# A change to a kernel

A Trainium2 kernel in Tile. Each change is traced through the code before it is run; then its result is given, and at the end why.

## The inputs

From the reference program:

~~~python
kernel_name = 'mk_macaron_d2_jaxref_r8_5292e3'
~~~

The reference program's inputs, by name, type and shape:

~~~text
L0_attn_x: float32 [2, 512, 512]
L0_attn_norm_w: float32 [512]
L0_attn_in_proj_w: float32 [18560, 512]
L0_attn_conv_w: float32 [10240, 4]
L0_attn_conv_b: float32 [10240]
L0_attn_dt_bias: float32 [128]
L0_attn_A_log: float32 [128]
L0_attn_Dp: float32 [128]
L0_attn_gnorm_w: float32 [8192]
L0_attn_out_proj_w: float32 [512, 8192]
L0_ffn_w1: int32 [5504, 64]
L0_ffn_s1: float32 [11008]
L0_ffn_w2: int32 [5504, 64]
L0_ffn_s2: float32 [11008]
L0_ffn_w3: int32 [5504, 64]
L0_ffn_s3: float32 [11008]
L1_attn_Wq: float32 [512, 512]
L1_attn_Wk: float32 [128, 512]
L1_attn_Wv: float32 [128, 512]
L1_attn_Wo: float32 [512, 512]
L1_ffn_Wq: float32 [64, 512]
L1_ffn_Wr: float32 [48, 64]
L1_ffn_aux_keys: float32 [128, 64]
L1_ffn_aux_values: float32 [128, 512]
L1_ffn_Wvd: float32 [32, 512]
L1_ffn_Wvu: float32 [512, 32]
L1_ffn_Wu1: float32 [128, 512]
L1_ffn_bu1: float32 [128]
L1_ffn_Wu2: float32 [1, 128]
L1_ffn_bu2: float32 [1]
L1_ffn_gate_w1: float32 []
L1_ffn_gate_bias: float32 []
L1_ffn_log_rel: float32 [128]
~~~

## The kernel

This version passes the check below. Parts that the changes do not touch are left out, as marked.

~~~python
from contextlib import ExitStack, contextmanager
import numpy as np
import concourse.bacc as bacc
import concourse.bass as bass
import concourse.tile as tile
from concourse import mybir
from concourse.bass_utils import run_bass_kernel_spmd as run_spmd
F32 = mybir.dt.float32
BF16 = mybir.dt.bfloat16
F32R = mybir.dt.float32r
I32 = mybir.dt.int32
AF = mybir.ActivationFunctionType
ALU = mybir.AluOpType
AX = mybir.AxisListType
P = 128
NB, S, D = 2, 512, 512
NT = NB * S // P
NC = S // P
KD = D // P
# ... lines 20 to 22 left out
def hidden_tiles():
    kinds = [list(range(i, HID // 32, 4)) for i in range(4)]
    tiles = [(k[4 * i : 4 * i + 4], [(n, 0, P)]) for n, k in enumerate(kinds) for i in range(2)]
    for n in range(3):
        rest = kinds[n][8:]
        if n < 2:
            tiles.append((rest + kinds[3][8 + n : 9 + n], [(n, 0, 96), (3, 96, P)]))
        else:
            tiles.append((rest + [HID // 32], [(n, 0, P)]))
    return tiles
HIDDEN = hidden_tiles()
NH, HP, NG = 128, 64, 8
PAIRS = NH // NG // 2
NPT = NH // 2
OT_HID, OT_B, OT_C, OT_DT = NPT, 2 * NPT, 2 * NPT + NG, 2 * NPT + 2 * NG
AH, AKV, HD = 32, 8, 16
BOT, RDIM, NSLOT, VB = 64, 48, 128, 32
BIG = 1e30
class Step:
    def __init__(self, g, b, q):
        self.g, self.b, self.q = g, b, q
        self.ct = g * PAIRS + q
        self.h0 = 2 * self.ct
        self.n = f"{self.ct}_{b}"
# ... lines 47 to 52 stand in the diff
        nc = self.nc
        self.const = ctx.enter_context(tc.tile_pool(name="const", bufs=1))
        self.xpool = ctx.enter_context(tc.tile_pool(name="xpool", bufs=1))
        self.dram = ctx.enter_context(
            tc.tile_pool(name="scratch", bufs=1, space=bass.MemoryType.DRAM)
        )
        masks = self.const.tile([P, 4, P], F32, name="masks")
        nc.sync.dma_start(out=masks, in_=a["masks"])
        self.ident = masks[:, 0, :]
        self.upper = masks[:, 1, :]
        self.below = masks[:, 2, :]
        self.ones = masks[:, 3, :]
        self.eps = self.const.tile([P, 2], F32, name="eps")
        nc.vector.memset(self.eps[:, 0:1], EPS)
        nc.vector.memset(self.eps[:, 1:2], 4.0 * EPS)
        self.npool = ctx.enter_context(tc.tile_pool(name="npool", bufs=1))
        self.x = [
            self.xpool.tile([P, D], F32, name=f"x{t}", tag=f"x{t}") for t in range(NT)
        ]
        self.normed = None
        self.load(0)
# ... lines 74 to 77 left out
    def ssm_const(self):
        with (
            self.tc.tile_pool(name="ssm_const", bufs=1) as pool,
            self.tc.tile_pool(name="early", bufs=1) as self.early,
        ):
            self.sc = pool
            self.small = pool.tile([P, 80 * 5 + 2 * NPT + KD], F32, name="small")
            self.later = pool.tile([P, S], F32, name="later")
            self.bias = pool.tile([P, 2, NH], F32, name="bias")
            yield
    @contextmanager
    def weights(self, name, w, w2):
        with (
            self.tc.tile_pool(name=f"w_{name}", bufs=w) as self.wpool,
            self.tc.tile_pool(name=f"w2_{name}", bufs=w2) as self.w2pool,
# ... lines 93 to 95 left out
    def banks(self, name, **tags):
        with ExitStack() as ctx:
            self.psum = {
                tag: ctx.enter_context(
                    self.tc.tile_pool(name=f"{name}_{tag}", bufs=n, space=bass.MemoryType.PSUM)
                )
                for tag, n in tags.items()
            }
            yield
    def ps(self, tag, shape, name):
        if tag not in self.psum:
            tag = "s"
        return self.psum[tag].tile(shape, F32, tag=tag, name=name)
    def w(self, src, name):
        t = self.wpool.tile([P, KD, P], F32, tag="w", name=name)
        self.nc.sync.dma_start(out=t, in_=src)
        return t
    def w2(self, src, name):
# ... lines 114 to 128 stand in the diff
            nc.vector.bn_aggr(out=mv[:, t, :], in_=st)
        def root(t, to):
            nc.scalar.activation(
                rstd[:, t:to], mv[:, t:to, 1], AF.Sqrt, bias=self.eps[:, 0:1]
            )
        def centre(t):
            r = rstd[:, t : t + 1]
            h = pool.tile([P, D], F32, tag="h", name=f"h_{tag}{t}", bufs=3)
            nc.vector.tensor_scalar(
                out=h, in0=self.x[t], scalar1=mv[:, t, 0:1], scalar2=r,
                op0=ALU.subtract, op1=ALU.mult,
            )
            done[t] = h if each is None else each(t, h)
        def start(t):
            stats(t)
            root(t, t + 1)
            r = rstd[:, t : t + 1]
            nc.vector.reciprocal(r, r)
            centre(t)
        def over(t, to):
            nc.vector.reciprocal(rstd[:, t:to], rstd[:, t:to])
        self.norm_steps = stats, root, over, centre
        def turn(t, bank="tr"):
            h = done.pop(t)
            pt = self.ps(bank, [P, KD, P], f"hps_{tag}{t}")
# ... lines 154 to 159 stand in the diff
            else:
                nc.vector.tensor_tensor(
                    out=dst, in0=pt, in1=gain.unsqueeze(2).to_broadcast([P, KD, P]), op=ALU.mult
                )
        return hT, start, turn
    def norm(self, tag, each=None, gain=None):
        hT, start, turn = self.norm_parts(tag, each, gain)
# ... lines 167 to 186 stand in the diff
            self.nc.vector.tensor_scalar(
                out=out,
                in0=in_,
                scalar1=28,
                scalar2=28,
                op0=ALU.logical_shift_left,
                op1=ALU.arith_shift_right,
            )
        else:
            self.nc.vector.tensor_scalar(
                out=out, in0=in_, scalar1=4, scalar2=None, op0=ALU.arith_shift_right
            )
    def unpack_in(self, pool, which, ht):
# ... lines 200 to 203 left out
        sc = pool.tile([P, KD, P], F32, tag="sc", name=f"sc{which}_{ht}", bufs=3)
        for half in range(2):
            rows = slice(half * 64, half * 64 + 64)
            nc.sync.dma_start(out=wi[rows], in_=q)
            nc.sync.dma_start(out=sc[rows], in_=s[half].partition_broadcast(64))
        wt = self.wpool.tile([P, KD, P], F32, tag="w", name=f"w{which}_{ht}")
        for half in range(2):
            rows = slice(half * 64, half * 64 + 64)
            self.nibble(wi[rows], wi[rows], half == 1)
        nc.vector.tensor_tensor(out=wt, in0=wi, in1=sc, op=ALU.mult)
        return wt
    def unpack_out(self, pool, ht):
        nc = self.nc
        wi = pool.tile([P, D], I32, tag="wi", name=f"wi2_{ht}", bufs=3)
        sc = pool.tile([P, D], F32, tag="sc", name=f"sc2_{ht}", bufs=3)
        nc.sync.dma_start(out=wi, in_=self.a["q2"][ht])
        for qd in range(4):
            rows = slice(qd * 32, qd * 32 + 32)
            nc.sync.dma_start(
                out=sc[rows], in_=self.a["s2"][ht, qd].partition_broadcast(32)
# ... lines 224 to 230 left out
        wt = self.w2pool.tile([P, D], F32, tag="w2", name=f"w2_{ht}")
        nc.vector.tensor_tensor(out=wt, in0=wi, in1=sc, op=ALU.mult)
        return wt
    def ffn_norm(self, n):
        hT, _, turn = self.norm_parts(f"f{n}")
        return hT, self.norm_steps, turn
    def ffn(self, n, then=None, during=None):
# ... lines 238 to 242 left out
        def weight(which, ht):
            if first:
                t = (
                    self.unpack_out(pool, ht)
                    if which == 2
                    else self.unpack_in(pool, which, ht)
                )
                keep = self.dram.tile(
                    list(t.shape), F32, name=f"keep{which}_{ht}", tag=f"k{which}_{ht}"
                )
                keeps.append((keep, t))
                self.kept[which, ht] = keep
                return t
            load = self.w2 if which == 2 else self.w
            return load(self.kept[which, ht], f"wk{which}_{ht}")
# ... lines 258 to 263 left out
        def product(dst, w, x, start=True, stop=True):
            for k in range(2):
                nc.tensor.matmul(
                    dst, lhsT=w[:, k, :], rhs=x[:, k, :],
                    start=start and k == 0, stop=stop and k == 1, skip_group_check=True,
                )
        def sums(ht):
# ... lines 271 to 284 left out
        def banks(b, *tags):
            return tuple(self.ps(tag, [P, S], f"f{i}{n}_{b}") for i, tag in enumerate(tags))
# ... lines 287 to 292 left out
        def gated(g, a):
            th = self.early.tile([P, S], F32, tag="th", name="th", bufs=2)
# ... lines 295 to 298 left out
        def begin(ht):
            w1, w3, s, u = ws[ht]
            g = act[ht]
            x, r2, r7 = st[ht] = tuple(
                self.ps(tag, [P, S], f"f{tag}{n}_{ht}") for tag in ("mm", "dd", "y")
# ... lines 304 to 310 left out
        def middle(ht):
            w1, w3, s, v = ws[ht]
            x, r2, r7 = st[ht]
# ... lines 314 to 332 left out
        with tc.tile_pool(name=f"ffn{n}", bufs=2) as pool, self.in_order():
# ... lines 334 to 345 left out
            hT, steps, turn = self.normed or self.ffn_norm(n)
            stats, root, over, centre = steps
# ... lines 348 to 410 left out
            parts = then() if then is not None else None
            if parts is not None:
                hT, start, turn = parts
            for t in range(NT):
                b, c = divmod(t, NC)
                po = self.ps("mm", [P, D], f"fo{n}_{t}")
                for ht in range(NHT):
                    nc.tensor.matmul(
                        po, lhsT=act[ht][:, b, c * P : (c + 1) * P], rhs=w2[ht],
# ... lines 420 to 432 left out
    def in_order(self):
        E = mybir.EngineType
        return self.tc.manual_schedule(engines={E.PE, E.DVE, E.Activation, E.Pool})
    def ssm(self, hT, start, turn):
        tc, nc = self.tc, self.nc
        self.hT, self.turn = hT, turn
# ... lines 439 to 448 left out
    def ssm_norm(self):
# ... lines 450 to 460 left out
        def each(t, h):
# ... lines 462 to 470 left out
    def dt_z(self, b):
        nc, (z, e, o) = self.nc, self.zeo
        bs = slice(b * NC, (b + 1) * NC)
        pz = self.ps("y", [P, NC, NH], f"pz{b}")
# ... lines 475 to 488 left out
    def dt_log(self, b):
        nc = self.nc
        bs = slice(b * NC, (b + 1) * NC)
# ... lines 492 to 497 left out
    def dt_rest(self, b):
        nc = self.nc
        bs = slice(b * NC, (b + 1) * NC)
# ... lines 501 to 511 left out
    def decay(self, b, name, tag):
        nc = self.nc
        bs = slice(b * NC, (b + 1) * NC)
# ... lines 515 to 521 left out
    def row(self, b, i, tag):
# ... lines 523 to 525 left out
        pt = self.ps(tag, [P, NC, P], f"rt{i}_{b}")
# ... lines 527 to 583 left out
    def first_tap(self, p, ct, name):
        w = self.convw[:, ct, :]
        acc = self.early.tile([P, S], F32, tag="acc", name=f"acc_{name}", bufs=2)
        self.nc.scalar.activation(acc, p, AF.Identity, bias=w[:, 4:5], scale=w[:, 3:4])
        return p, w, acc, name
    def conv_taps(self, p, w, acc, name):
# ... lines 590 to 594 left out
        th = self.early.tile([P, S], F32, tag="th", name=f"th_{name}", bufs=2)
# ... lines 596 to 613 left out
            sh["th" + name] = self.conv_taps(*c)
# ... lines 615 to 622 left out
    def group_bt(self, g, b):
        nc, sh = self.nc, self.sh[g, b]
        pt = self.ps("tr", [P, NC, P], f"bt{g}_{b}")
# ... lines 626 to 629 left out
    def group_cb(self, g, b):
        nc, sh = self.nc, self.sh[g, b]
        pc = self.ps("tr", [P, NC, P], f"cb{g}_{b}")
        for c in range(NC):
            cs = slice(c * P, (c + 1) * P)
# ... lines 635 to 669 left out
            self.po = [self.ps("po", [P, D], f"po{p2.n}_{c}") for c in range(NC)]
# ... lines 671 to 675 left out
    def period(self, n):
        nc, sp, a = self.nc, self.sp, self.a
        at = lambda i: self.steps[i] if 0 <= i < len(self.steps) else None
# ... lines 679 to 748 left out
        for one in late:
# ... lines 750 to 752 left out
        if p2 is not None:
            if n != len(self.steps):
                self.gather(p2)
            if p2.q == PAIRS - 1:
                pr = self.ps("tr", [P, NC], f"pr{p2.n}")
# ... lines 758 to 772 left out
        if cur is not None:
            if n > 0:
                nc.scalar.activation(cur.M[1], cur.M[1], AF.Exp)
            th = self.conv_taps(*conv)
# ... lines 777 to 789 left out
        elif p2 is not None and p2.q == PAIRS - 1:
            for half in range(2):
                add = self.early.tile([P, 2, D], F32, tag="ez"[half], name=f"add{p2.n}_{half}", bufs=1)
# ... lines 793 to 797 left out
        if p1 is not None:
            py = self.ps("y", [P, S], f"py{p1.n}")
            for c in range(NC):
                cs = slice(c * P, (c + 1) * P)
                for i in range(2):
                    ch = slice(i * HP, (i + 1) * HP)
                    nc.tensor.matmul(
                        py[ch, cs], lhsT=hc[:, c, ch],
# ... lines 806 to 808 left out
            for c in range(1, NC):
                cs = slice(c * P, (c + 1) * P)
                for i in range(2):
                    ch = slice(i * HP, (i + 1) * HP)
                    nc.tensor.matmul(
                        py[ch, cs], lhsT=st[:, c - 1, ch],
                        rhs=p1.Cs[:, i, cs.start - P : cs.stop - P],
# ... lines 816 to 818 left out
            nc.vector.scalar_tensor_tensor(
                out=p1.yg, in0=p1.hid, scalar=self.skip[:, p1.ct : p1.ct + 1], in1=py,
                op0=ALU.mult, op1=ALU.add,
# ... lines 822 to 826 left out
            else:
                sq = sp.tile([P, S], F32, tag="sq", name=f"sq{p1.n}", bufs=1)
                nc.scalar.activation(sq, p1.yg, AF.Square)
                nc.gpsimd.tensor_tensor(out=self.ssum, in0=self.ssum, in1=sq, op=ALU.add)
# ... lines 831 to 835 left out
        for one in late:
            one[2]()
        if n == len(self.steps):
            centre(2)
            turn(0)
            turn(1, "mm")
            centre(3)
        elif n == len(self.steps) + 1:
            self.normed[2](2, "dd")
            self.normed[2](3, "mm")
        elif n >= len(self.steps) - NC:
            if n == len(self.steps) - NC:
                self.normed = self.ffn_norm(1)
            self.normed[1][0](n - len(self.steps) + NC)
        self.setup_later(n)
        if cur is not None:
            if n:
                cur.pg = self.project(self.gw[cur.ct], b, f"pg{cur.n}")
            cur.pt = self.ps("tr", [P, NC, P], f"ht{cur.n}")
            for c in range(NC):
                nc.tensor.transpose(
# ... lines 857 to 862 stand in the diff
            ("m_wq", [P, KD, BOT]), ("m_wr", [BOT, RDIM]), ("m_keys", [BOT, NSLOT]),
# ... lines 864 to 870 stand in the diff
        sc = m["sc"] = pool.tile([P, 3], F32, name="m_sc")
        nc.sync.dma_start(out=sc, in_=a["m_sc"].partition_broadcast(P))
        nc.vector.tensor_scalar(out=sc, in0=sc, scalar1=0.5, scalar2=None, op0=ALU.mult)
        p = self.ps("tr", [P, S], "p_rk")
        nc.tensor.matmul(
            p[:RDIM, :NSLOT], lhsT=m["m_wr"], rhs=m["m_keys"], start=True, stop=True
        )
        m["rk"] = pool.tile([RDIM, NSLOT], F32, name="m_rk")
        nc.scalar.copy(m["rk"], p[:RDIM, :NSLOT])
        p = self.ps("tr", [P, S], "p_vd")
        for k in range(KD):
            nc.tensor.matmul(
# ... lines 883 to 889 stand in the diff
        m["slots"] = pool.tile([P, D], F32, name="m_slots")
        nc.scalar.copy(m["slots"], p)
    def memory(self, n, then=None):
        nc, m = self.nc, self.m
        with self.tc.tile_pool(name=f"mem{n}", bufs=1) as pool:
            mv2 = pool.tile([P, NT, 2], F32, name=f"mv2_{n}")
            def each(t, h):
                st = pool.tile([P, 6], F32, tag="bn2", name=f"bn2_{n}{t}", bufs=3)
                nc.vector.bn_stats(out=st, in_=h)
                nc.vector.bn_aggr(out=mv2[:, t, :], in_=st)
                nc.vector.scalar_tensor_tensor(
# ... lines 901 to 907 stand in the diff
            nc.vector.tensor_reduce(out=tot, in_=lv, axis=AX.X, op=ALU.add)
            pt = self.ps("tr", [P, 1], f"ptot{n}")
            nc.tensor.matmul(pt, lhsT=self.ones, rhs=tot, start=True, stop=True)
            nc.vector.tensor_scalar(
                out=tot, in0=pt, scalar1=1.0 / (NB * S), scalar2=1e-6, op0=ALU.mult, op1=ALU.add
            )
            nc.vector.reciprocal(tot, tot)
            u = pool.tile([P, NT], F32, name=f"u{n}")
            nc.vector.tensor_scalar(
                out=u, in0=lv, scalar1=tot, scalar2=0.5, op0=ALU.mult, op1=ALU.mult
            )
            sums = pool.tile([P, NT], F32, name=f"wsum{n}")
            learned = self.ps("y", [P, NT], f"learned{n}")
            wT = []
            for b in range(NB):
                pz = self.ps("mm", [P, S], f"pz{n}_{b}")
                for k in range(KD):
                    nc.tensor.matmul(
                        pz, lhsT=m["m_wu1"][:, k, :], rhs=hT[b][:, k, :],
# ... lines 927 to 929 left out
                nc.scalar.activation(z, pz, AF.Identity, bias=m["m_cols"][:, 0:1])
                th = pool.tile([P, S], F32, tag="zt", name=f"zt{n}_{b}", bufs=2)
                nc.vector.tensor_tensor(out=th, in0=z, in1=z, op=ALU.mult)
                nc.vector.tensor_scalar(
                    out=th, in0=th, scalar1=0.044715, scalar2=1.0, op0=ALU.mult, op1=ALU.add
                )
                nc.vector.tensor_tensor(out=th, in0=th, in1=z, op=ALU.mult)
                nc.scalar.activation(th, th, AF.Tanh, scale=float(np.sqrt(2.0 / np.pi)))
                nc.vector.scalar_tensor_tensor(
                    out=th, in0=th, scalar=1.0, in1=z, op0=ALU.add, op1=ALU.mult
                )
                for c in range(NC):
                    t = b * NC + c
                    nc.tensor.matmul(
                        learned[:, t : t + 1], lhsT=th[:, c * P : (c + 1) * P],
                        rhs=m["m_cols"][:, 1:2], start=True, stop=True,
                    )
                pq = self.ps("mm", [P, S], f"pq{n}_{b}")
                for k in range(KD):
                    nc.tensor.matmul(
                        pq[:BOT], lhsT=m["m_wq"][:, k, :], rhs=hT[b][:, k, :],
                        start=k == 0, stop=k == KD - 1,
                    )
                q = pool.tile([BOT, S], F32, tag="q", name=f"q{n}_{b}", bufs=2)
                nc.scalar.copy(q, pq[:BOT])
                pr = self.ps("mm", [P, S], f"prq{n}_{b}")
                nc.tensor.matmul(pr[:RDIM], lhsT=m["m_wr"], rhs=q, start=True, stop=True)
                rq = pool.tile([RDIM, S], F32, tag="rq", name=f"rq{n}_{b}", bufs=2)
                nc.scalar.copy(rq, pr[:RDIM])
                pw = self.ps("tr", [P, NC, P], f"pw{n}_{b}")
                for c in range(NC):
                    t = b * NC + c
                    cs = slice(c * P, (c + 1) * P)
                    ps = self.ps("dd", [P, 2, NSLOT], f"psc{n}_{t}")
                    nc.tensor.matmul(ps[:, 0, :], lhsT=rq[:, cs], rhs=m["rk"], start=True, stop=True)
# ... lines 965 to 967 left out
                    sc, at = (
# ... lines 969 to 976 left out
                    top = pool.tile([P, 8], F32, tag="top", name=f"top{n}_{t}", bufs=2)
                    rest = pool.tile([P, NSLOT], F32, tag="rest", name=f"rest{n}_{t}", bufs=2)
# ... lines 979 to 993 left out
                w = pool.tile([P, NC, P], F32, tag="wT", name=f"wT{n}_{b}", bufs=2)
# ... lines 995 to 997 left out
            nc.scalar.activation(g, learned, AF.Tanh, bias=m["sc"][:, 0:1], scale=0.25)
            nc.vector.tensor_scalar(
                out=g, in0=g, scalar1=1.0, scalar2=1.25, op0=ALU.add, op1=ALU.mult
            )
            nc.vector.tensor_tensor(out=g, in0=g, in1=u, op=ALU.add)
            for one, two, op0, op1 in (
                (0.0, 5.0, ALU.max, ALU.min),
                (0.5, 1.0 / 1.5, ALU.subtract, ALU.mult),
                (0.0, 1.0, ALU.max, ALU.min),
            ):
                nc.vector.tensor_scalar(
                    out=g, in0=g, scalar1=one, scalar2=two, op0=op0, op1=op1
                )
            nc.scalar.activation(
                g, g, AF.Tanh, bias=m["sc"][:, 2:3], scale=m["sc"][:, 1:2]
            )
            nc.vector.tensor_scalar(
                out=g, in0=g, scalar1=1.0, scalar2=0.5, op0=ALU.add, op1=ALU.mult
            )
            nc.vector.scalar_tensor_tensor(
                out=g, in0=g, scalar=0.05, in1=g, op0=ALU.is_ge, op1=ALU.mult
            )
            nc.vector.reciprocal(sums, sums)
            nc.vector.scalar_tensor_tensor(
                out=g, in0=g, scalar=0.5, in1=sums, op0=ALU.mult, op1=ALU.mult
            )
            with self.in_order():
                if then is not None:
                    hT, _, turn = then()
                    stats, root, over, centre = self.norm_steps
                for t in range(NT):
                    b, c = divmod(t, NC)
                    po = self.ps("mm", [P, D], f"pmo{n}_{t}")
                    nc.tensor.matmul(
                        po, lhsT=wT[b][:, c, :], rhs=m["slots"], start=True, stop=True
                    )
                    nc.vector.scalar_tensor_tensor(
                        out=self.x[t], in0=po, scalar=g[:, t : t + 1], in1=self.x[t],
                        op0=ALU.mult, op1=ALU.add,
                    )
                    if then is None:
                        continue
                    stats(t)
                    if t % NC == NC - 1:
                        root(t + 1 - NC, t + 1)
                    if t == NC:
                        over(0, NC)
                        for one in range(NC):
                            if one == NC - 1:
                                turn(0)
                            centre(one)
                        for one in range(1, NC):
                            turn(one)
                if then is not None:
                    over(NC, NT)
# ... lines 1053 to 1058 stand in the diff
        self.ws = {t: self.w(a["a_wqk"][t], f"a_wqk{t}") for t in (4, 0, 1, 2, 3)}
        self.rope = pool.tile([P, 4, S], F32, name="rope")
        nc.sync.dma_start(out=self.rope, in_=a["rope"])
        self.future = pool.tile([P, S], F32, name="future")
        nc.sync.dma_start(out=self.future, in_=a["a_future"])
        self.spread = pool.tile([P, 7, P], F32R, name="spread")
        self.pick = pool.tile([P, 8, P], F32R, name="pick")
        nc.gpsimd.dma_start(out=self.spread, in_=a["a_spread"])
        nc.gpsimd.dma_start(out=self.pick, in_=a["a_pick"])
        self.awo = [self.w2(a["a_wo"][k], f"a_wo{k}") for k in range(KD)]
        self.mask = pool.tile([P, 2, P], BF16, name="mask")
        nc.gpsimd.tensor_copy(self.mask[:, 0, :], self.ident)
        nc.gpsimd.tensor_scalar(
            out=self.mask[:, 1, :], in0=self.below, scalar1=-BIG, scalar2=None, op0=ALU.mult
        )
        self.V = [pool.tile([P, NC, AKV, 32], F32, name=f"V{b}") for b in range(NB)]
# ... lines 1075 to 1077 left out
        self.tops = [pool.tile([P, 4, 32], F32, name=f"top{i}") for i in range(NC)]
        for top in self.tops:
            nc.gpsimd.memset(top, 0.0)
    def attention(self, hT, *norm):
        self.hT = hT
        with self.tc.tile_pool(name="attn", bufs=1) as pool:
            self.ap = pool
            self.q2 = [pool.tile([P, NB, S], F32R, name=f"q2_{t}") for t in range(8)]
            self.k2 = [
                [pool.tile([P, NB, S], F32R, name=f"k2_{t}{i}") for i in range(2)]
                for t in range(2)
            ]
            self.mT, self.O = {}, {}
            with self.in_order():
                self.attend(*norm)
    def attend(self, turn, centre):
# ... lines 1094 to 1097 left out
        def measure(n=1):
            for one in ahead[:n]:
                self.maxima(0, 0, *one)
            del ahead[:n]
        for n in range(len(first) + 2):
            if n > 1:
                self.rotated(*first[n - 2])
            p = self.ps("pq", [P, 2, S], f"pqk_{n}") if n <= len(first) else None
            for half in range(2):
                if n < len(first):
                    self.qk(*first[n], half, p[:, 0, :])
                if n > 3:
                    measure()
                if n < NC and not half:
                    turn(NC + n, "mx")
            if n == 0:
                centre(NT - 1)
# ... lines 1115 to 1118 left out
            if n > 1:
                b, u = first[n - 2]
                tags = ("mx", "mx", "av", "s") if u == 4 else ("av", "s")
                for i, tag in enumerate(tags):
                    self.spread_out(b, u, i, tag)
        measure(len(ahead))
        self.turn_maxima(0, 0)
        jobs = {}
        def job(n, j, f, *args):
            jobs.setdefault((n, j), []).append((f, args))
        for t, u in ((0, 4), (2, 0), (4, 1), (6, 2), (8, 3)):
            job(t, 1, self.qk, 1, u, 0)
            job(t, 2, self.qk, 1, u, 1)
            job(t, 3, self.rotate, 1, u)
            job(t + 1, 0, self.rotated, 1, u)
            for i in range(4 if u == 4 else 2):
# ... lines 1135 to 1143 stand in the diff
        tiles = [(b, t) for b in range(NB) for t in range(8)]
        steps = [(b, t, j) for b, t in tiles for j in range(NC)]
        order = {
            0: (units[0], "weigh", "weights", "normalise", units[1]),
            1: ("weights", units[2], "weigh", units[3]),
            2: ("weights", units[4], "weigh", units[5]),
            3: ("weights", "weigh"),
        }
        for n, (b, t, j) in enumerate(steps):
            to = tiles[n // NC + 1] if n // NC + 1 < len(tiles) else None
            for one in order[j]:
                if one == "weights":
                    self.weights_of(b, t, j)
                elif one == "weigh":
                    if n:
                        self.weigh(*steps[n - 1])
                elif one == "normalise":
                    if n:
                        self.normalise(*tiles[n // NC - 1])
                elif to:
                    self.maxima(*to, *one)
            for f, args in jobs.get((n // NC, j), ()):
                f(*args)
            if j == NC - 1 and to:
                self.turn_maxima(*to)
        self.weigh(*steps[-1])
        self.normalise(*tiles[-1])
        k = KD - 1
        pt = self.ps("s", [P, NC, P], "pot_last")
        oT = self.ap.tile([P, NC, P], F32, tag="oT", name="oT_last", bufs=3)
        for c in range(NC):
            o = self.O[1][:, c].rearrange("p t d -> p (t d)")
            self.nc.tensor.transpose(pt[:, c, :], o[:, k * P :], self.ident)
        self.nc.scalar.copy(oT, pt)
        for c in range(NC):
            self.out_product(1, c, k, KD, "mx", {k: oT[:, c, :]})
    def parts(self, hi, lo, x):
        self.nc.scalar.copy(hi, x)
        self.nc.vector.tensor_tensor(out=lo, in0=x, in1=hi, op=ALU.subtract)
    def qk(self, b, u, half, p=None):
        nc, pool = self.nc, self.ap
        if half == 0:
            self.st[b, u] = {"p": self.ps("s", [P, S], f"pqk{u}_{b}") if p is None else p}
        st = self.st[b, u]
        ks = range(2 * half, 2 * half + 2)
        for k in ks:
            nc.tensor.matmul(
                st["p"], lhsT=self.ws[u][:, k, :], rhs=self.hT[b][:, k, :],
                start=k == 0, stop=k == KD - 1,
            )
        if half == 0:
# ... lines 1195 to 1200 left out
        r = pool.tile([P, 2, S], F32, tag="r2", name=f"r{u}_{b}", bufs=2)
# ... lines 1202 to 1226 left out
    def spread_out(self, b, u, n, tag):
        nc = self.nc
        parts = self.st[b, u]["rparts"]
# ... lines 1230 to 1237 left out
        half, i = divmod(n, 2)
# ... lines 1239 to 1250 left out
    def maxima(self, b, t, first, *tiles):
        nc = self.nc
        ps = [self.ps("mx", [P, S], f"s{b}_{t}_{tiles[0]}_{first + y}") for y in range(2)]
        at, o = {}, 0
# ... lines 1255 to 1265 left out
        for y in range(2):
            s = first + y
            for i in tiles:
                nk = (i + 1) * P
                junk = self.ap.tile([P, S], F32, tag="junk", name=f"j{b}_{t}_{i}_{s}", bufs=2)
                nc.vector.tensor_tensor_reduce(
                    out=junk[:, :nk], in0=ps[y][:, at[i]], in1=self.future[:, S - nk :],
                    scale=1.0, scalar=-3e38, op0=ALU.add, op1=ALU.max,
                    accum_out=self.tops[i][:, s, t : t + 1],
                )
    def turn_maxima(self, b, t):
        nc = self.nc
        pt = self.ps("s", [P, NC, P], f"pm{b}_{t}")
        for i, top in enumerate(self.tops):
# ... lines 1280 to 1288 left out
        ps = [self.ps("pq", [P, 2, S], f"w{b}_{t}_{j}_{x}") for x in range(2)]
# ... lines 1290 to 1310 left out
    def weigh(self, b, t, j):
        nc = self.nc
        if j == 0:
            self.av = self.ps("av", [P, S], f"av{b}_{t}")
# ... lines 1315 to 1322 left out
        if j == NC - 1:
            self.oraw = self.ap.tile([P, S], F32, tag="oraw", name=f"oraw{b}_{t}", bufs=2)
            nc.scalar.copy(self.oraw, self.av)
    def normalise(self, b, t):
        nc = self.nc
        pt = self.ps("s", [P, NC, 4, 32], f"po{b}_{t}")
        for c in range(NC):
            nc.tensor.transpose(
                pt[:, c, :, :].rearrange("p s d -> p (s d)"), self.oraw[:, c * P : (c + 1) * P],
                self.ident,
            )
        if b not in self.O:
            self.O[b] = self.xpool.tile([P, NC, 8, 4 * HD], F32, tag=f"hT{b}", name=f"O{b}")
        r = self.ap.tile([P, NC, 4], F32, tag="r", name=f"r{b}_{t}", bufs=2)
        nc.vector.reciprocal(r, pt[:, :, :, HD])
        nc.vector.tensor_tensor(
            out=self.O[b][:, :, t, :].rearrange("p c (s d) -> p c s d", d=HD),
            in0=pt[:, :, :, :HD],
            in1=r.unsqueeze(3).to_broadcast([P, NC, 4, HD]), op=ALU.mult,
        )
    def out_turn(self, b, c, k0, k1):
        nc = self.nc
        o = self.O[b][:, c].rearrange("p t d -> p (t d)")
        pt = self.ps("s", [P, KD, P], f"pot{b}_{c}_{k0}")
        for k in range(k0, k1):
            nc.tensor.transpose(pt[:, k, :], o[:, k * P : (k + 1) * P], self.ident)
# ... lines 1349 to 1351 left out
        nc.scalar.copy(oT[:, k0:k1, :], pt[:, k0:k1, :])
    def out_product(self, b, c, k0, k1, tag, oT=None):
        nc = self.nc
        oT = oT or {k: self.oT[b, c][:, k, :] for k in range(k0, k1)}
        po = self.ps(tag, [P, D], f"pao{b}_{c}_{k0}")
        for k in range(k0, k1):
            nc.tensor.matmul(po, lhsT=oT[k], rhs=self.awo[k], start=k == k0, stop=k == k1 - 1)
        xt = self.x[b * NC + c]
        nc.vector.tensor_tensor(out=xt, in0=po, in1=xt, op=ALU.add)
    def store(self):
        for t in range(NT):
            self.nc.sync.dma_start(out=self.out[t * P : (t + 1) * P, :], in_=self.x[t])
def body(tc, a, out):
    with ExitStack() as ctx:
        k = Kernel(tc, ctx, a, out)
        four = {"tr": 2, "mm": 2, "dd": 2, "y": 2}
        with k.ssm_const(), k.weights("a", 20, 12):
            with k.banks("psum_a", **four):
                parts = k.ffn(0, k.ssm_norm, k.ssm_setup)
            k.ssm(*parts)
            with k.banks("psum_d", **four):
                k.ffn(1)
        with k.banks("psum_e", dd=2, y=2, tr=2, mm=2):
            k.memory_setup(ctx.enter_context(tc.tile_pool(name="memory", bufs=1)))
# ... lines 1376 to 1385 stand in the diff
    m = np.zeros((P, 4, P), np.float32)
    m[:, 0] = i[:, None] == i[None]
    m[:, 1] = i[:, None] <= i[None]
    m[:, 2] = i[:, None] > i[None]
    m[:, 3] = 1
    return m
def spreads():
    m = np.zeros((P, 7, P), np.float32)
    for s in range(0, P, HD):
        for d in range(HD // 2):
            m[s + d + HD // 2, 0, s + d] = -1
            m[s + d, 0, s + d + HD // 2] = 1
    for half in range(2):
        for s in range(4):
            for d in range(HD):
                i, o = 64 * half + HD * s + d, 32 * s + d
                m[i, 1 + 2 * half, o] = m[i, 2 + 2 * half, o + HD] = 1
                m[i, 5 + half, o] = m[i, 5 + half, o + HD] = 1
    return m
def picks():
    m = np.zeros((4, 32, 8, P), np.float32)
# ... lines 1407 to 1409 left out
def rope():
    freq = np.float32(1.0) / np.float32(10000.0) ** (
        np.arange(0, HD, 2, dtype=np.float32) / np.float32(HD)
    )
    ang = np.outer(freq, np.arange(S, dtype=np.float32))
    head = np.stack([np.tile(f(ang), (2, 1)) for f in (np.cos, np.sin)], axis=1)
    head = np.concatenate([head * np.float32(0.25), head], axis=1)
    return np.tile(head, (P // HD, 1, 1)).astype(np.float32)
def w_tiles(w):
    o, i = w.shape
    return w.reshape(o // P, P, i // P, P).transpose(0, 3, 2, 1)
def by_hidden(v, block=1):
    n = 32 // block
    v = np.pad(v, [(0, n)] + [(0, 0)] * (v.ndim - 1))
    blocks = np.concatenate([t[0] for t in HIDDEN])
    return v.reshape(-1, n, *v.shape[1:])[blocks].reshape(-1, *v.shape[1:])
def layout(v):
    a = {"x": v["L0_attn_x"].reshape(NB * S, D), "masks": masks()}
    later = np.arange(P)[:, None] < np.arange(P)[None]
    a["later"] = np.tile(later, (1, NC)).astype(np.float32)
# ... lines 1430 to 1435 left out
    w = by_hidden(np.concatenate([w, w], axis=1).reshape(D, HID).T)
    a["q2"] = w.reshape(NHT, P, D)
    s = np.repeat(v["L0_ffn_s2"], 2).reshape(D, HID // 32).T
    s = by_hidden(s, 32)
    a["s2"] = s.reshape(NHT, 4, D)
# ... lines 1441 to 1443 left out
    a["ssm_small"] = np.concatenate(
# ... lines 1445 to 1450 left out
        axis=1,
# ... lines 1452 to 1493 left out
~~~

## The check

Each version is built for the chip and then run in the instruction-level simulator with its race detector on. The run must end, and the outputs must be finite and agree with the reference within bounds. A version can fail by a data race, a semaphore race, a deadlock, NaN or inf, wrong values, a read of memory that it has not written, or a refusal by the build. The simulator fills memory that was never written with NaN and refuses most reads of bytes that still belong to an earlier tile. Tile gives a tile its slot at its first write; tiles of one tag take their slots in the order in which the code first writes them, while other ready work may be reordered; a deadlock over slots is found when the kernel is built. The race detector takes semaphore waits and drains, with what follows from them, as order. Queue order serves between TensorE's matmuls and transposes, except in the row-tile case below; on another engine it does not order a compute instruction's write after an earlier compute instruction's read, whatever the distance. It also counts as data races, when nothing orders them, two engines on one PSUM bank and 32-partition quadrant, reads included; two matmuls from different row tiles of one tiling mode into one bank and quadrant; and two Pool instructions in which different Q7 cores both read or both write the same 16 partitions, the cores being counted from each operand's start partition. A wait on an engine's compute instruction covers its earlier compute instructions. Most reads of SBUF or PSUM bytes last written under another tensor's name are refused, padding included.

## Change 1, to the kernel above

~~~diff
--- before.py
+++ after.py
@@ -47,6 +47,162 @@
     def after(self):
         g, b = divmod(NB * self.g + self.b + 1, NB)
         return (g, b) if g < NG else None
+class Memory:
+    def __init__(self, k, n, pool, work):
+        self.k, self.nc, self.n, self.pool, self.work = k, k.nc, n, pool, work
+        self.hT, self.start, self.turn = k.norm_parts(f"m{n}", self.half, lazy=True)
+        self.steps = k.norm_steps
+        self.mv, self.rstd = k.norm_values
+        self.sums = pool.tile([P, NT], F32, name=f"wsum{n}")
+        self.u = pool.tile([P, NT], F32, name=f"u{n}")
+        self.g = pool.tile([P, NT], F32, name=f"gate{n}")
+        self.th, self.q, self.rq, self.at, self.wT = {}, {}, {}, {}, {}
+    @property
+    def m(self):
+        return self.k.m
+    def half(self, t, h):
+        x = self.k.x[t]
+        self.nc.vector.scalar_tensor_tensor(
+            out=x, in0=h, scalar=0.5, in1=x, op0=ALU.mult, op1=ALU.add
+        )
+        return h
+    def spread(self):
+        nc, n, lv = self.nc, self.n, self.u
+        nc.vector.tensor_tensor(out=lv, in0=self.mv[:, :, 1], in1=self.rstd, op=ALU.mult)
+        nc.vector.tensor_tensor(out=lv, in0=lv, in1=self.rstd, op=ALU.mult)
+        nc.scalar.activation(lv, lv, AF.Ln, bias=self.k.ones[:, 0:1])
+        tot = self.pool.tile([P, 1], F32, name=f"tot{n}")
+        nc.vector.tensor_reduce(out=tot, in_=lv, axis=AX.X, op=ALU.add)
+        pt = self.k.ps("y", [P, 1], f"ptot{n}")
+        nc.tensor.matmul(pt, lhsT=self.k.ones, rhs=tot, start=True, stop=True)
+        nc.vector.tensor_scalar(
+            out=tot, in0=pt, scalar1=1.0 / (NB * S), scalar2=1e-6, op0=ALU.mult, op1=ALU.add
+        )
+        nc.vector.reciprocal(tot, tot)
+        nc.vector.tensor_scalar(
+            out=lv, in0=lv, scalar1=tot, scalar2=0.5, op0=ALU.mult, op1=ALU.mult
+        )
+    def learn(self, b):
+        nc, n, m = self.nc, self.n, self.m
+        pz = self.k.ps("dd", [P, S], f"pmz{n}_{b}")
+        for k in range(KD):
+            nc.tensor.matmul(
+                pz, lhsT=m["m_wu1"][:, k, :], rhs=self.hT[b][:, k, :],
+                start=k == 0, stop=k == KD - 1,
+            )
+        z, th = self.work("acc", f"mz{n}_{b}"), self.work("th", f"mt{n}_{b}")
+        nc.scalar.activation(z, pz, AF.Identity, bias=m["m_cols"][:, 0:1])
+        self.th[b] = z, th
+    def gelu(self, b):
+        nc, (z, th) = self.nc, self.th[b]
+        nc.vector.tensor_tensor(out=th, in0=z, in1=z, op=ALU.mult)
+        nc.vector.tensor_scalar(
+            out=th, in0=th, scalar1=0.044715, scalar2=1.0, op0=ALU.mult, op1=ALU.add
+        )
+        nc.vector.tensor_tensor(out=th, in0=th, in1=z, op=ALU.mult)
+        nc.scalar.activation(th, th, AF.Tanh, scale=float(np.sqrt(2.0 / np.pi)))
+    def learned(self, b):
+        nc, n, m = self.nc, self.n, self.m
+        z, th = self.th.pop(b)
+        nc.vector.scalar_tensor_tensor(
+            out=th, in0=th, scalar=1.0, in1=z, op0=ALU.add, op1=ALU.mult
+        )
+        pl = self.k.ps("y", [P, NC], f"pl{n}_{b}")
+        for c in range(NC):
+            nc.tensor.matmul(
+                pl[:, c : c + 1], lhsT=th[:, c * P : (c + 1) * P], rhs=m["m_cols"][:, 1:2],
+                start=True, stop=True,
+            )
+        g = self.g[:, b * NC : (b + 1) * NC]
+        nc.scalar.activation(g, pl, AF.Tanh, bias=m["sc"][:, 0:1], scale=0.25)
+    def query(self, b):
+        nc, n, m = self.nc, self.n, self.m
+        pq = self.k.ps("dd", [P, S], f"pmq{n}_{b}")
+        for k in range(KD):
+            nc.tensor.matmul(
+                pq[:BOT], lhsT=m["m_wq"][:, k, :], rhs=self.hT[b][:, k, :],
+                start=k == 0, stop=k == KD - 1,
+            )
+        q = self.q[b] = self.work("q", f"mq{n}_{b}")[:BOT]
+        nc.scalar.copy(q, pq[:BOT])
+    def route(self, b):
+        nc, n, m, q = self.nc, self.n, self.m, self.q[b]
+        pr = self.k.ps("dd", [P, S], f"pmr{n}_{b}")
+        nc.tensor.matmul(pr[:RDIM], lhsT=m["m_wr"], rhs=q, start=True, stop=True)
+        rq = self.rq[b] = self.work("rq", f"mrq{n}_{b}")[:RDIM]
+        nc.scalar.copy(rq, pr[:RDIM])
+    def score(self, b, c):
+        nc, n, m = self.nc, self.n, self.m
+        t = b * NC + c
+        cs = slice(c * P, (c + 1) * P)
+        ps = self.k.ps("y", [P, 2, NSLOT], f"psc{n}_{t}")
+        nc.tensor.matmul(ps[:, 0, :], lhsT=self.rq[b][:, cs], rhs=m["rk"], start=True, stop=True)
+        nc.tensor.matmul(ps[:, 1, :], lhsT=self.q[b][:, cs], rhs=m["m_keys"], start=True, stop=True)
+        sc, at, rest = (
+            self.pool.tile([P, NSLOT], F32, tag=x, name=f"{x}{n}_{t}", bufs=1 + (x == "at"))
+            for x in ("sc", "at", "rest")
+        )
+        for i, (dst, size) in enumerate(((sc, RDIM), (at, BOT))):
+            nc.vector.scalar_tensor_tensor(
+                out=dst, in0=ps[:, i, :], scalar=1.0 / float(np.sqrt(size)), in1=m["rel"],
+                op0=ALU.mult, op1=ALU.add,
+            )
+        top = self.pool.tile([P, 8], F32, tag="top", name=f"top{n}_{t}", bufs=2)
+        nc.vector.max(out=top, in_=sc)
+        nc.vector.match_replace(out=rest, in_to_replace=top, in_values=sc, imm_value=-3e38)
+        nc.vector.tensor_tensor(out=rest, in0=rest, in1=sc, op=ALU.is_equal)
+        nc.vector.scalar_tensor_tensor(
+            out=at, in0=rest, scalar=-BIG, in1=at, op0=ALU.mult, op1=ALU.add
+        )
+        nc.vector.tensor_reduce(out=top[:, 0:1], in_=at, axis=AX.X, op=ALU.max, negate=True)
+        nc.scalar.activation(
+            at, at, AF.Exp, bias=top[:, 0:1], accum_out=self.sums[:, t : t + 1]
+        )
+        self.at[t] = at
+    def weight(self, b, c):
+        nc, n = self.nc, self.n
+        if c == 0:
+            self.wT[b] = self.work("wT", f"mw{n}_{b}")
+        pw = self.k.ps("dd", [P, P], f"pmw{n}_{b}_{c}")
+        nc.tensor.transpose(pw, self.at.pop(b * NC + c), self.k.ident)
+        nc.scalar.copy(self.wT[b][:, c * P : (c + 1) * P], pw)
+    def gate(self, b):
+        nc, m = self.nc, self.m
+        bs = slice(b * NC, (b + 1) * NC)
+        g, sums = self.g[:, bs], self.sums[:, bs]
+        nc.vector.tensor_scalar(
+            out=g, in0=g, scalar1=1.0, scalar2=1.25, op0=ALU.add, op1=ALU.mult
+        )
+        nc.vector.tensor_tensor(out=g, in0=g, in1=self.u[:, bs], op=ALU.add)
+        for one, two, op0, op1 in (
+            (0.0, 5.0, ALU.max, ALU.min),
+            (0.5, 1.0 / 1.5, ALU.subtract, ALU.mult),
+            (0.0, 1.0, ALU.max, ALU.min),
+        ):
+            nc.vector.tensor_scalar(out=g, in0=g, scalar1=one, scalar2=two, op0=op0, op1=op1)
+        nc.scalar.activation(g, g, AF.Tanh, bias=m["sc"][:, 2:3], scale=m["sc"][:, 1:2])
+        nc.vector.reciprocal(sums, sums)
+        nc.vector.tensor_scalar(
+            out=g, in0=g, scalar1=1.0, scalar2=0.5, op0=ALU.add, op1=ALU.mult
+        )
+        nc.vector.scalar_tensor_tensor(
+            out=g, in0=g, scalar=0.05, in1=g, op0=ALU.is_ge, op1=ALU.mult
+        )
+        nc.vector.scalar_tensor_tensor(
+            out=g, in0=g, scalar=0.5, in1=sums, op0=ALU.mult, op1=ALU.mult
+        )
+    def add(self, t):
+        nc = self.nc
+        b, c = divmod(t, NC)
+        po = self.k.ps("mm", [P, D], f"pmo{self.n}_{t}")
+        nc.tensor.matmul(
+            po, lhsT=self.wT[b][:, c * P : (c + 1) * P], rhs=self.m["slots"],
+            start=True, stop=True,
+        )
+        x = self.k.x[t]
+        nc.vector.scalar_tensor_tensor(
+            out=x, in0=po, scalar=self.g[:, t : t + 1], in1=x, op0=ALU.mult, op1=ALU.add
+        )
 class Kernel:
     def __init__(self, tc, ctx, a, out):
         self.tc, self.nc, self.a, self.out = tc, tc.nc, a, out
@@ -114,15 +270,14 @@
         t = self.w2pool.tile([P, D], F32, tag="w2", name=name)
         self.nc.sync.dma_start(out=t, in_=src)
         return t
-    def norm_parts(self, tag, each=None, gain=None):
+    def norm_parts(self, tag, each=None, gain=None, lazy=False):
         nc, pool = self.nc, self.npool
         mv = pool.tile([P, NT, 2], F32, tag="mv", name=f"mv_{tag}", bufs=2)
         rstd = pool.tile([P, NT], F32, tag="rstd", name=f"rstd_{tag}", bufs=2)
-        hT = [
-            self.xpool.tile([P, KD, S], F32, tag=f"hT{b}", name=f"hT{b}_{tag}")
-            for b in range(NB)
-        ]
+        new = lambda b: self.xpool.tile([P, KD, S], F32, tag=f"hT{b}", name=f"hT{b}_{tag}")
+        hT = [None if lazy else new(b) for b in range(NB)]
         done = {}
+        self.norm_values = mv, rstd
         def stats(t):
             st = pool.tile([P, 6], F32, tag="bnst", name=f"bnst_{tag}{t}", bufs=3)
             nc.vector.bn_stats(out=st, in_=self.x[t])
@@ -154,6 +309,8 @@
             for k in range(KD):
                 nc.tensor.transpose(pt[:, k, :], h[:, k * P : (k + 1) * P], self.ident)
             c = t % NC
+            if hT[t // NC] is None:
+                hT[t // NC] = new(t // NC)
             dst = hT[t // NC][:, :, c * P : (c + 1) * P]
             if gain is None:
                 nc.scalar.copy(dst, pt)
@@ -167,20 +324,6 @@
         for t in range(NT):
             start(t)
             turn(t)
-        return hT
-    def norm_in_order(self, tag, each):
-        with self.in_order():
-            hT, _, turn = self.norm_parts(tag, each)
-            stats, root, over, centre = self.norm_steps
-            for b in range(NB):
-                for t in range(b * NC, (b + 1) * NC):
-                    stats(t)
-                root(b * NC, (b + 1) * NC)
-            for b in range(NB):
-                over(b * NC, (b + 1) * NC)
-                for t in range(b * NC, (b + 1) * NC):
-                    centre(t)
-                    turn(t)
         return hT
     def nibble(self, out, in_, low):
         if low:
@@ -857,6 +1000,9 @@
                     cur.pt[:, c, :], cur.hid[:, c * P : (c + 1) * P], self.ident
                 )
     def memory_setup(self, pool):
+        with self.tc.tile_pool(name="mem_made", bufs=1) as made:
+            self.memory_constants(pool, made)
+    def memory_constants(self, pool, made):
         nc, a = self.nc, self.a
         m = self.m = {}
         for name, shape in (
@@ -864,7 +1010,8 @@
             ("m_vals", [P, KD, NSLOT]), ("m_wvd", [P, KD, VB]), ("m_wvu", [VB, D]),
             ("m_wu1", [P, KD, P]), ("m_cols", [P, 2]),
         ):
-            m[name] = pool.tile(shape, F32, name=name)
+            at = made if name in ("m_vals", "m_wvd", "m_wvu") else pool
+            m[name] = at.tile(shape, F32, name=name)
             nc.sync.dma_start(out=m[name], in_=a[name])
         m["rel"] = pool.tile([P, NSLOT], F32, name="m_rel")
         nc.sync.dma_start(out=m["rel"], in_=a["m_rel"].partition_broadcast(P))
@@ -883,7 +1030,7 @@
                 p[:VB, :NSLOT], lhsT=m["m_wvd"][:, k, :], rhs=m["m_vals"][:, k, :],
                 start=k == 0, stop=k == KD - 1,
             )
-        vd = pool.tile([VB, NSLOT], F32, name="m_vd")
+        vd = made.tile([VB, NSLOT], F32, name="m_vd")
         nc.scalar.copy(vd, p[:VB, :NSLOT])
         p = self.ps("tr", [P, D], "p_vu")
         nc.tensor.matmul(p, lhsT=vd, rhs=m["m_wvu"], start=True, stop=True)
@@ -901,7 +1048,7 @@
                     out=self.x[t], in0=h, scalar=0.5, in1=self.x[t], op0=ALU.mult, op1=ALU.add
                 )
                 return h
-            hT = (self.norm_in_order if n else self.norm)(f"m{n}", each)
+            hT = self.norm(f"m{n}", each)
             lv = pool.tile([P, NT], F32, name=f"lv{n}")
             nc.scalar.activation(lv, mv2[:, :, 1], AF.Ln, bias=self.ones[:, 0:1])
             tot = pool.tile([P, 1], F32, name=f"tot{n}")
@@ -1053,6 +1200,45 @@
                     for t in range(NC, NT - 1):
                         centre(t)
                     return hT, turn, centre
+    def begin_last(self, pool):
+        pairs = {}
+        def work(tag, name):
+            if tag == "wT":
+                return pool.tile([P, S], F32, name=name)
+            if self.tail is not None:
+                return self.tail.tile([P, S], F32, name=name)
+            if tag in ("acc", "q"):
+                pair = self.ap.tile([P, 2, S], F32, tag="r2", name=name, bufs=2)
+                pairs["th" if tag == "acc" else "rq"] = pair[:, 1, :]
+                return pair[:, 0, :]
+            return pairs.pop(tag)
+        self.last, self.tail = Memory(self, 1, pool, work), None
+    def end_last(self):
+        m = self.last
+        stats, root, over, centre = m.steps
+        with self.in_order():
+            for t in range(NC, NT):
+                stats(t)
+            root(NC, NT)
+            over(NC, NT)
+            for t in range(NC, NT):
+                centre(t)
+                m.turn(t)
+        m.spread()
+        m.learn(1)
+        m.gelu(1)
+        m.query(1)
+        m.route(1)
+        m.learned(1)
+        m.gate(0)
+        for c in range(NC):
+            m.score(1, c)
+            m.weight(1, c)
+        for t in range(NC):
+            m.add(t)
+        m.gate(1)
+        for t in range(NC, NT):
+            m.add(t)
     def attention_setup(self, pool):
         nc, a = self.nc, self.a
         self.wv = self.w(a["a_wv"], "a_wv")
@@ -1135,9 +1321,23 @@
                 n, j = divmod(4 * t + 5 + i, 4)
                 job(n, j, self.spread_out, 1, u, i, "s")
         job(3, 3, self.project_values, 1)
+        m = self.last
+        stats, root, over, centre = m.steps
+        def at(n, f, *args):
+            job(*divmod(n, NC), f, *args)
         for c in range(NC):
-            job(9 + c, 1, self.out_turn, 0, c, 0, KD)
-            job(9 + c, 2, self.out_product, 0, c, 0, KD, "s")
+            at(37 + 2 * c, self.out_turn, 0, c, 0, KD)
+            at(38 + 2 * c, self.out_product, 0, c, 0, KD, "s")
+            at(38 + 2 * c, stats, c)
+            at(46 + c, centre, c)
+            at(47 + c, m.turn, c)
+            at(56 + 2 * c - (c == 3), m.score, 0, c)
+            at(57 + 2 * c - (c == 3), m.weight, 0, c)
+        at(45, root, 0, NC)
+        jobs[divmod(46, NC)].insert(0, (over, (0, NC)))
+        for n, f in ((51, m.learn), (52, m.query), (53, m.gelu), (54, m.route), (55, m.learned)):
+            at(n, f, 0)
+        for c in range(NC):
             for j, f, *tag in ((1, self.out_turn), (2, self.out_product, "mx")):
                 n, j = divmod(4 * 14 + j + c, 4)
                 job(n, j, f, 1, c, 0, KD - 1, *tag)
@@ -1376,10 +1576,12 @@
             ctx.enter_context(k.weights("b", 6, 4))
             k.attention_setup(ctx.enter_context(tc.tile_pool(name="attn_const", bufs=1)))
             parts = k.memory(0, lambda: k.norm_parts("a"))
-        with k.banks("psum_b", pq=2, mx=2, av=1, s=1):
-            k.attention(*parts)
-        with k.banks("psum_c", **four):
-            k.memory(1)
+        with tc.tile_pool(name="mem1", bufs=1) as pool:
+            k.begin_last(pool)
+            with k.banks("psum_b", pq=2, mx=2, av=1, s=1):
+                k.attention(*parts)
+            with k.banks("psum_c", **four), tc.tile_pool(name="mem2", bufs=1) as k.tail:
+                k.end_last()
         k.store()
 def masks():
     i = np.arange(P)
~~~

### Trace

1. Hunks in order.
 - New class `Memory`: the memory layer cut into pieces. PSUM tags "dd", "y", "mm"; SBUF tags "sc", "at", "rest", "top"; tiles `wsum`, `u`, `gate`, `tot`; a `work` callback supplies scratch.
 - `norm_parts`: `lazy`, so the `hT{b}` tile is made at the first `turn`; `norm_values` is published.
 - `turn`: makes the lazy tile. `norm_in_order` is removed.
 - `memory_setup`: `m_vals`, `m_wvd`, `m_wvu`, `m_vd` go to a short-lived pool `made`.
 - `memory`: always calls `self.norm`.
 - `begin_last`, `end_last`: scratch and tail.
 - `attend`: jobs for batch 0 at steps 37 to 62.
 - `body`: pools "mem1" and "mem2"; `memory(1)` is gone.

2. PSUM during attention. `banks("psum_b", pq=2, mx=2, av=1, s=1)`: a `pq` tile is [P,2,S] F32, 4 KiB, so 4+2+1+1 = 8 banks. `ps` sends unknown tags to "s", so "tr", "dd" and "y" all land on the single "s" slot. Can one "s" tile be held while a later one is needed before its last read? Each new function writes one tile and reads it before returning: `learn` (4 matmuls, Identity), `query`, `route`, `learned` (4 one-column matmuls, Tanh), `score` (2 matmuls, 2 DVE reads), `weight` (transpose, copy), `turn` (4 transposes, copy). The one multi-step holder is `qk`, over j=1 to 2 of tiles 0,2,4,6,8, with `rotated` at 36. New work starts at 37, where `out_turn` meets `spread_out` as before (old job (9,1) is also 37). No slot cycle appears.

3. Job times, with 16×4 = 64 steps, the last being (15,3).
 - `out_turn(0,c)` at 37,39,41,43; `out_product(0,c)` at 38,40,42,44, then `stats(c)` in the same list, appended after it.
 - `root(0,4)` at 45. At 46 the list holds `centre(0)`; key `divmod(46, 4)` = (11,2) exists, and `insert(0, (over, (0, NC)))` puts `over` first, unpacked as `f(*args)`.
 - 47: `turn(0)`, `centre(1)`; 50: `turn(3)`; 51 `learn`, 52 `query`, 53 `gelu`, 54 `route`, 55 `learned`.
 - `score` at 56,58,60,61; `weight` at 57,59,61,62. At 61 the c=2 trip appended `weight(2)` before c=3 appended `score(3)`.
 Every read follows its write in code order. The last step used is 62.

4. Does x[0..3] hold the attention result when `stats(c)` reads it? `normalise(0,7)` runs at step 32, `out_turn` covers k 0 to 3, and `out_product` adds all KD products into `xt` before `stats`. Afterwards `half` adds 0.5*h, as the old `each` did. Closed.

5. The hT slots, `xpool` bufs=1. Tag hT0 goes hT0_a, then O0 (first write at `normalise(0,0)`), then hT0_m1 (first write at `turn(0)`, step 47). The last read of O0 is `out_turn(0,3)` at 43, so the slot can be released before 47. Had `lazy` not been there, the tile() call alone would still take no slot. Tag hT1: O1 is last read by the final transposes of `attend`; hT1_m1 is first written in `end_last` at `turn(4)`. `learn(0)` reads all 512 columns after turns 0 to 3. Closed.

6. Scratch. `work("acc")` takes an "r2" tile [P,2,S] F32 and leaves its other half in `pairs["th"]`; `learn` asks for "th" next. `work("q")` at 52 takes the second r2 slot and `route` pops "rq". r2 has bufs=2 and is earlier used by `rotate`, last at 35 with its finish at 36 and spreads at 37 and 38. By 51 both slots can be freed. Shape and dtype equal those of `rotate`. `q` is rows :64 of a half, written by `copy` from `pq[:BOT]`; `rq` is rows :48; only those rows are read. Batch 0 needs neither after `score(0,3)`, step 61, so closing `attn` leaves nothing alive there. In `end_last`, `self.tail` is the "mem2" pool and each tile has its own name. `wT` comes from "mem1", which outlives both. Closed.

7. Small tags. "at" has 2 bufs, `at[t]` being last read by `weight`; at 60 `score(2)` needs at0's slot, freed at 57. "sc" and "rest" have 1 buf and are done inside `score`. mv and rstd have 2 bufs: m1 takes the slot of m0, whose readers precede attention. h has 3 bufs and centre and turn alternate. No cycle.

8. Name shadowing in `attend`: `stats, root, over, centre = m.steps` rebinds parameter `centre`. Its printed use, `centre(NT - 1)`, is in the earlier loop, and `turn` is not rebound. `k.norm_steps` is overwritten by `begin_last`, but the old norm's closures were already handed over in `parts`. Closed.

9. Values. The old code took the variance of h; the new one is var*rstd*rstd, with h = (x-mean)*rstd, which is the same quantity. `spread` runs after `over(NC, NT)`, so all 8 columns of `rstd` are reciprocals and all `mv` columns are written. `gate(0)` follows `spread` and the four `accum_out` columns of batch 0; `gate(1)` follows `score(1,3)` and `learned(1)`. Its arithmetic matches the old sequence line by line, with Tanh now done in `learned`. `wT[:, c*P:]` equals the old `wT[b][:, c, :]`. Both score matmuls put `start=True` in one bank at disjoint columns; the Trainium skill says the flag clears bits, not data, so the first half keeps its result as nothing accumulates.

10. Operand legality. DVE ops take one PSUM input (`po` with x, `ps` with `rel`); GpSimd gets nothing new; matmul outputs stay within a bank. The K=48 and K=64 matmuls of `score` start at partition 0, so neither begins in another row strip. Tile orders TensorE writes against DVE and ACT reads of a bank.

11. `made` pool: `m_vals`, `m_wvd`, `m_wvu`, `vd` are read only in the setup matmuls; no `Memory` line uses them. The printed caller of `norm_in_order` is replaced.

12. SBUF during attention. Added in mem1: sc 512, at 1024, rest 512, top 64, wT 2×2048, wsum, u and gate 96, tot 32: 6336 bytes. Removed from the memory pool: 2048+512+2048+512 = 5120. Net growth is 1216 bytes. The printed tiles come to roughly 165 KiB against about 208; those of `weights_of` and the rest of attention stand in left-out lines, so the total cannot be formed.

13. Tail with `four` (8 banks): "dd" takes pz, pq, pr, pw; "y" takes ptot, pl, psc; "mm" the adds. Each tile is read right after it is written, so two slots each suffice without a cycle. x is stored after the adds.

14. No fault is found. The riskiest new access is hT0_m1 over O0's bytes, closed by `at(37 + 2 * c, self.out_turn, 0, c, 0, KD)` ending at 43 before `turn(0)` at 47. What remains is the unformable space total and hidden lines. The forecast is a pass.

Verdict before the run: it passes the check (chance of passing: 84 in 100).

### Result

The version passed the check. It also gave the right result on a Trainium2 chip.

## Why change 1 passed

A near version deadlocked:

~~~text
DeadlockException: Deadlock detected!
Tile pot1_0_0_18024 (needed by I-18025, InstMatmult from kernel.py::1549) is waiting for a slot of tag 's' of pool 'psum_b_s' (bufs=1); all of that tag's slots are held by pmw1_0_18022.
If the tiles on a line above must be live at the same time, raise bufs= for their tag or give some of them another tag.
  line 1693, in kernel: with tile.TileContext(nc) as tc:
~~~

From that version to this one:

~~~diff
--- before.py
+++ after.py
@@ -163,9 +163,8 @@
         nc, n = self.nc, self.n
         if c == 0:
-            self.pw = self.k.ps("dd", [P, NC, P], f"pmw{n}_{b}")
-        nc.tensor.transpose(self.pw[:, c, :], self.at.pop(b * NC + c), self.k.ident)
-        if c == NC - 1:
-            w = self.wT[b] = self.work("wT", f"mw{n}_{b}")
-            nc.scalar.copy(w, self.pw.rearrange("p c t -> p (c t)"))
+            self.wT[b] = self.work("wT", f"mw{n}_{b}")
+        pw = self.k.ps("dd", [P, P], f"pmw{n}_{b}_{c}")
+        nc.tensor.transpose(pw, self.at.pop(b * NC + c), self.k.ident)
+        nc.scalar.copy(self.wT[b][:, c * P : (c + 1) * P], pw)
     def gate(self, b):
         nc, m = self.nc, self.m
~~~

The easiest place to break was `weight`. During attention `psum_b` opens only pq, mx, av and s, so `ps` turns its "dd" into "s", a tag with one slot.

The near version made `self.pw` a tile of four 128-column blocks, first written at c == 0, and copied it out only at c == NC - 1. Here those calls fall at steps 57 and 62. `out_turn(1, 0)` also falls at step 57, appended after `weight(0, 0)`, and writes `pot1_0_0` in "s". In that version the slot could be freed only by a copy needing later transposes, and attention runs in written order on the PE. The message says this: `pot1_0_0_18024` waits for tag 's', held by `pmw1_0_18022`.

The passing version takes `pw = self.k.ps("dd", [P, P], f"pmw{n}_{b}_{c}")` per c, and `nc.scalar.copy(self.wT[b][:, c * P : (c + 1) * P], pw)` ends its use inside the same call. The collected result now lives in SBUF, in `wT`. The rule comes from the message, the `ps` code and the written order: with bufs=1, where engines run in written order, a tile's last read must not depend on work written behind another tile of that tag.

The trace in hindsight. The forecast was right. Step 2 decided it: it maps "dd" and "y" to "s" and lists `weight` as "transpose, copy" before returning. Its list omits `out_turn(1, c)` at steps 57 to 60, the contender that the near version's message names; that does not change its conclusion. Step 14 ranks `hT0_m1` over the O0 bytes as riskiest; the near run shows the "s" slot as the place that broke.

False: step 12, "roughly 165 KiB"; the printed attention-time tiles recount to about 171 KiB. Its 6336, 5120 and 1216 bytes hold.

Step 6 (the readers of the old r2 tiles) and step 12 rested partly on left-out lines; the passing build settles the space doubt, and the chip run gave the right result.

To carry over. When work is interleaved into a phase whose PSUM tags fall back to a one-slot tag, check that each tile of that tag is read out before the next tile of the tag is written, above all one filled over several scheduled calls.
